# A change to a kernel

A Trainium2 kernel in raw Bass. Each change is traced through the code before it is run; then its result is given, and at the end why.

## The inputs

The reference program's inputs, by name, type and shape:

~~~text
x: float32 [16, 128, 128]
ctx_768: float32 [16, 77, 96]
mask_BxS_bk0: bool [16, 128]
g_xattn: float32 [2]
g_ffn: float32 [2]
L0_xattn_wq: float32 [128, 128]
L0_xattn_bq: float32 [128]
L0_xattn_wk: float32 [96, 128]
L0_xattn_bk: float32 [128]
L0_xattn_wv: float32 [96, 128]
L0_xattn_bv: float32 [128]
L0_xattn_wo: float32 [128, 128]
L0_xattn_bo: float32 [128]
L0_ffn_w1: float32 [8, 512, 128]
L0_ffn_w2: float32 [8, 128, 256]
L0_ffn_router_w: float32 [8, 128]
L1_xattn_Wq: float32 [128, 128]
L1_xattn_Wkv: float32 [256, 96]
L1_ffn_W_r: float32 [128, 128]
L1_ffn_W_k: float32 [128, 128]
L1_ffn_W_v: float32 [128, 128]
L1_ffn_mu_r: float32 [128]
L1_ffn_mu_k: float32 [128]
~~~

## The kernel

This version passes the check below. Parts that the changes do not touch are left out, as marked.

~~~python
from contextlib import ExitStack
import concourse.bass as bass
from concourse import mybir
F32 = mybir.dt.float32
F32R = mybir.dt.float32r
U8 = mybir.dt.uint8
ALU = mybir.AluOpType
ACT = mybir.ActivationFunctionType
AX = mybir.AxisListType
P = 128
KM = 64
KR = 16
LN_EPS = 1e-5
def flamingo_kernel(nc, x, ctx_768, mask_BxS_bk0, g_xattn, g_ffn, wq0, bq0, wk0, bk0, wv0, bv0, wo0, bo0,
                    w1, w2, router_w, wq1, wkv1, w_r, w_k, w_v, mu_r, mu_k, out):
    B, S, D = x.shape
    _, S2, DC = ctx_768.shape
    E, I2, _ = w1.shape
    I = I2 // 2
    H = 16
    DH = D // H
# ... lines 22 to 24 left out
    COLS = MAIN + REST
    CH = COLS // P
    RG = P // 32
    HG = H // RG
    CM = MAIN // P
    NQ = B // 4
    assert S == P and D == P and H * DH == P and 0 < NR <= KR and B % 4 == 0 and E == 8 and I == 2 * P
    with ExitStack() as ctx:
        def sb(name, shape, dt=F32, stack=ctx):
            return stack.enter_context(nc.sbuf_tensor(name, shape, dt))
        def sem(name, stack=ctx):
            return stack.enter_context(nc.semaphore(name))
        bank = [ctx.enter_context(nc.psum_tensor(f"bank{i}", [P, 512], F32)) for i in range(4)]
        scores_ps = ctx.enter_context(nc.psum_tensor("scores_ps", [P, 4 * 512], F32))
        def pbank(i):
            return bank[i][:, :] if i < 4 else scores_ps[:, (i - 4) * 512:(i - 3) * 512]
        xs = sb("xs", [P, B, D])
        mv = sb("mv", [P, B, 2])
        rstd = sb("rstd", [P, B])
# ... lines 44 to 48 left out
        ident = sb("ident", [P, P])
        tg = sb("tg", [P, 4])
        kT = sb("kT", [P, 2, B, S2])
        vc = sb("vc", [P, B, 2, 2, D])
# ... lines 53 to 55 left out
        wq0_sb = sb("wq0_sb", [P, D])
        bq_col = sb("bq_col", [P, 1])
        wo_tg = sb("wo_tg", [P, D])
        bias_bc = sb("bias_bc", [P, D])
        wq1T = sb("wq1T", [P, D])
        valid = sb("valid", [P, B])
        w_rT = sb("w_rT", [P, D])
        w_kT = sb("w_kT", [P, D])
        w_vT = sb("w_vT", [P, D])
        mus = sb("mus", [P, 4])
# ... lines 66 to 69 left out
        combT = sb("combT", [P, NQ, 512], F32R)
        w1h = sb("w1h", [P, E, I2], F32R)
        w1l = sb("w1l", [P, E, I2], F32R)
        w2h = sb("w2h", [P, E, 2, D], F32R)
        w2l = sb("w2l", [P, E, 2, D], F32R)
        x_loaded = [sem(f"x_loaded{q}") for q in range(NQ)]
        out_stored = sem("out_stored")
        def finish_stats(dve, stats_step):
            even, odd = bns[:, :, 0, :], bns[:, :, 1, :]
            dve.tensor_tensor(st[:, 0, :], even[:, :, 1], odd[:, :, 1], ALU.subtract).then_inc(stats_step, 1)
            dve.tensor_tensor(st[:, 1, :], even[:, :, 1], odd[:, :, 1], ALU.add).then_inc(stats_step, 1)
            dve.tensor_tensor(st[:, 2, :], even[:, :, 2], odd[:, :, 2], ALU.add).then_inc(stats_step, 1)
            dve.wait_ge(stats_step, 3)
            dve.tensor_scalar(mv[:, :, 0], st[:, 1, :], 0.5, None, ALU.mult).then_inc(stats_step, 1)
            dve.scalar_tensor_tensor(st[:, 0, :], st[:, 0, :], 0.25, st[:, 0, :], ALU.mult, ALU.mult
                                     ).then_inc(stats_step, 1)
            dve.wait_ge(stats_step, 5)
            dve.scalar_tensor_tensor(mv[:, :, 1], st[:, 2, :], 1.0 / D, st[:, 0, :], ALU.mult, ALU.add
                                     ).then_inc(stats_step, 1)
        def finish_rstd(pool, stats_step, eps_added):
            pool.wait_ge(stats_step, 6)
            pool.tensor_scalar(veps[:], mv[:, :, 1], LN_EPS, 1.0, ALU.add, ALU.mult).then_inc(eps_added, 1)
            pool.wait_ge(eps_added, 1)
            pool.tensor_tensor(rstd[:], veps[:], neg_half[:], ALU.pow)
# ... lines 94 to 97 left out
        pr = sb("pr", [P, 2, COLS])
        pT = sb("pT", [P, COLS])
        work = sb("work", [P, 4, 2, D])
        xn, xnT, qT, tmp = (work[:, i] for i in range(4))
# ... lines 102 to 109 left out
        with ExitStack() as su:
            yrep = sb("yrep", [DC, B, 2, P], stack=su)
            w1_sb = sb("w1_sb", [P, E, 4, P], stack=su)
            wk01 = sb("wk01", [DC, 2, D], stack=su)
            wv01 = sb("wv01", [DC, 2, D], stack=su)
            w2_sb = sb("w2_sb", [P, E, I], stack=su)
            wq1_sb = sb("wq1_sb", [P, D], stack=su)
            wkv_sb = sb("wkv_sb", [P, 2, DC], stack=su)
            ffn_sb = sb("ffn_sb", [P, 3, D], stack=su)
            router_sb = sb("router_sb", [E, D], stack=su)
            wo_sb = sb("wo_sb", [P, D], stack=su)
            bk_col = sb("bk_col", [P, 1], stack=su)
            bv_col = sb("bv_col", [P, 1], stack=su)
            bo_row = sb("bo_row", [1, D], stack=su)
            bo_tg = sb("bo_tg", [1, D], stack=su)
# ... lines 125 to 127 left out
            yT = pr[0:DC, 0, 0:B * S2].rearrange("p (b k) -> p b k", b=B)
# ... lines 129 to 148 left out
            k_done = sem("k_done", su)
            k_copied = sem("k_copied", su)
            v_done = sem("v_done", su)
# ... lines 152 to 162 left out
            with nc.Block() as block:
                @block.sync
                def _(sp):
                    sp.dma_start(y_sb, ctx_768.rearrange("b k c -> k b c")).then_inc(y_loaded, 16)
                    for dst, src in (
# ... lines 168 to 175 left out
                        (mus[:, 0:1], mu_r.rearrange("(d o) -> d o", o=1)),
                        (mus[:, 1:2], mu_k.rearrange("(d o) -> d o", o=1)),
                        (g_sb[:, 0:2], g_xattn.partition_broadcast(P)), (g_sb[:, 2:4], g_ffn.partition_broadcast(P)),
                    ):
                        sp.dma_start(dst, src).then_inc(small_loaded, 16)
                    for q in range(NQ):
                        sp.dma_start(xs[:, 4 * q:4 * q + 4, :], x_dram[:, 4 * q:4 * q + 4, :]).then_inc(x_loaded[q], 16)
# ... lines 183 to 188 left out
                def _(pool):
                    pool.memset(ident[:], 0.0).then_inc(zeroed, 1)
# ... lines 191 to 202 left out
                    pool.affine_select(out=ident[:], in_=ident[:], compare_op=ALU.not_equal, fill=1.0, base=0,
# ... lines 204 to 226 left out
                    pool.wait_ge(k_done, 6)
                    pool.memset(pr[:], 0.0)
                    finish_rstd(pool, stats_step, eps_added)
                @block.tensor
                def _(pe):
                    pe.wait_ge(ident_ready, 1)
                    pe.wait_ge(y_loaded, 16)
                    for n, group in enumerate(YG):
                        for i, b in enumerate(group):
                            mm = pe.transpose(pbank(n)[0:DC, i * S2:(i + 1) * S2], y_sb[:, b, :], ident[0:S2, 0:S2])
                        mm.then_inc(yT_done, 1)
                    pe.wait_ge(small_loaded, 16 * SMALL)
                    pe.wait_ge(mask_float, 1)
                    pe.transpose(pbank(3)[:, 0:128], wq1_sb[:], ident[:])
                    for i in range(2):
                        pe.transpose(pbank(3)[0:DC, 128 + 128 * i:256 + 128 * i], wkv_sb[:, i, :], ident[:])
                    pe.transpose(pbank(3)[:, 384:384 + B], mask_f, ident[0:B, 0:B])
                    pe.transpose(pbank(3)[:, 400:400 + E], router_sb[:], ident[0:E, 0:E]).then_inc(small_T, 1)
                    for i in range(3):
                        mm = pe.transpose(pbank(4)[:, 128 * i:128 * i + 128], ffn_sb[:, i, :], ident[:])
                    mm.then_inc(small_T, 1)
# ... lines 248 to 250 left out
                    for layer in range(2):
                        for group in YG:
# ... lines 253 to 255 left out
                            pe.matmul(pbank(5 + n % 3)[:, 0:w], wk01[:, layer, :],
                                      yT[:, group[0]:group[-1] + 1, :], start=True, stop=True).then_inc(k_done, 1)
                            n += 1
                    pe.wait_ge(yrep_ready, 2)
                    for b in range(B):
                        if b >= 2:
                            pe.wait_ge(v_copied_dve if b % 2 else v_copied_act, b // 2)
                        for part in range(2):
                            mm = pe.matmul(pbank(b % 2)[:, 256 * part:256 * part + 256], yrep[:, b, part, :],
                                           wv01[:], start=True, stop=True)
                        mm.then_inc(v_done, 1)
                    pe.wait_ge(scaled, 3)
                    pe.matmul(pbank(2)[:, 0:D], bv_bc, wo_tg[:], start=True, stop=False)
                    pe.matmul(pbank(2)[:, 0:D], ones_row[:], bo_tg[:], start=False, stop=True).then_inc(bias_done, 1)
                    n = 0
                    for pair in range(E // 2):
                        pe.wait_ge(w_loaded[pair], 32)
                        for g in range(3):
# ... lines 274 to 278 left out
                            for i in range(4):
                                src = (w1_sb[:, 2 * pair + g, i, :] if g < 2 else
                                       w2_sb[:, 2 * pair + i // 2, P * (i % 2):P * (i % 2) + P])
                                mm = pe.transpose(pbank(3 + n % 2)[:, P * i:P * i + P], src, ident[:])
                            mm.then_inc(wT_done, 1)
                            n += 1
                @block.scalar
                def _(act):
                    act.wait_ge(small_loaded, 16 * SMALL)
                    act.activation(tg[:], g_sb[:], ACT.Tanh).then_inc(tg_ready, 1)
                    for n, group in enumerate(YG):
                        act.wait_ge(yT_done, n + 1)
                        act.copy(yT[:, group[0]:group[-1] + 1, :],
                                 pbank(n)[0:DC, 0:len(group) * S2]).then_inc(yT_copied, 1)
                    act.wait_ge(small_T, 1)
                    act.copy(wk01[:, 1, :], pbank(3)[0:DC, 128:256]).then_inc(small_copied, 1)
                    act.copy(wv01[:, 1, :], pbank(3)[0:DC, 256:384]).then_inc(small_copied, 1)
                    act.copy(wq1T[:], pbank(3)[:, 0:128]).then_inc(small_copied, 1)
                    act.copy(valid[:], pbank(3)[:, 384:384 + B])
                    act.wait_ge(zeroed, 12)
                    act.copy(routerh[:, 0:E], pbank(3)[:, 400:400 + E]).then_inc(router_high, 1)
                    act.wait_ge(small_T, 2)
                    act.copy(w_rT[:], pbank(4)[:, 0:128])
                    act.copy(w_kT[:], pbank(4)[:, 128:256])
                    act.copy(w_vT[:], pbank(4)[:, 256:384]).then_inc(small_copied, 1)
                    n = 0
                    for layer in range(2):
                        for group in YG:
                            act.wait_ge(k_done, n + 1)
# ... lines 308 to 311 left out
                    for b in range(0, B, 2):
                        act.wait_ge(v_done, b + 1)
                        act.copy(vc[:, b].rearrange("p a l d -> p (a l d)"), pbank(0)).then_inc(v_copied_act, 1)
                    act.wait_ge(bias_done, 1)
                    act.copy(bias_bc[:], pbank(2)[:, 0:D])
                    for n in range(3 * E // 2):
                        pair, g = n // 3, n % 3
                        act.wait_ge(wT_done, n + 1)
                        act.copy(w1h[:, 2 * pair + g, :] if g < 2 else
# ... lines 321 to 323 left out
                def _(dve):
                    dve.wait_ge(small_loaded, 16 * SMALL)
                    dve.tensor_copy(mask_f, mask_u8[:]).then_inc(mask_float, 1)
                    dve.tensor_scalar(mus[:, 2:4], mus[:, 0:2], -1.0, 1.0, ALU.mult, ALU.add)
                    dve.wait_ge(tg_ready, 1)
                    dve.wait_ge(zeroed, 12)
                    dve.tensor_scalar(wo_tg[:], wo_sb[:], tg[:, 0:1], None, ALU.mult).then_inc(scaled, 1)
                    dve.tensor_scalar(bo_tg[:], bo_row[:], tg[0:1, 0:1], None, ALU.mult).then_inc(scaled, 1)
                    dve.tensor_scalar(bv_bc, ones_pp, bv_col[:, 0:1], None, ALU.mult).then_inc(scaled, 1)
# ... lines 333 to 340 left out
                    for b in range(B):
                        if b % 4 == 0:
                            dve.wait_ge(x_loaded[b // 4], 16)
                        if b % 2:
                            dve.wait_ge(v_done, b + 1)
                            dve.tensor_copy(vc[:, b].rearrange("p a l d -> p (a l d)"),
                                            pbank(1)).then_inc(v_copied_dve, 1)
                        dve.bn_stats(bns[:, b].rearrange("p a s -> p (a s)"), xs[:, b, :]).then_inc(stats, 1)
# ... lines 349 to 356 left out
        def attention(layer):
            with ExitStack() as at:
                def s_(name):
                    return sem(f"{name}{layer}", at)
                xn_ready = s_("xn_ready")
# ... lines 362 to 385 left out
                res_done = s_("res_done")
# ... lines 387 to 389 left out
                tile_xs = xs[:].rearrange("p (g u) d -> p g u d", u=2)
                tile_mv = mv[:].rearrange("p (g u) s -> p g u s", u=2)
                tile_bns = bns[:].rearrange("p (g u) a s -> p g u (a s)", u=2)
                tile_rstd = rstd[:].rearrange("p (g u) -> p g u", u=2)
# ... lines 394 to 397 left out
                o_ps, out_ps = bank[1][:, 0:P], bank[1][:, P:2 * P]
# ... lines 399 to 404 left out
                def pr_main(u):
                    return pr[:, u, 0:MAIN].rearrange("p (g h k) -> p g h k", g=RG, h=HG)
                def pr_rest(u):
                    return pr[:, u, MAIN:COLS].rearrange("p (g h k) -> p g h k", g=RG, h=HG)[:, :, :, 0:NR]
# ... lines 409 to 425 left out
                with nc.Block() as block:
                    @block.gpsimd
                    def _(pool):
                        def build_keys(g, u):
                            pool.tensor_tensor(
                                kbd[:, u, :].rearrange("p (h k) -> p h k", h=H),
                                tile_kT[:, g, u, :].unsqueeze(1).to_broadcast([P, H, S2]),
                                head_mask[:].unsqueeze(2).to_broadcast([P, H, S2]), ALU.mult).then_inc(kbd_ready, 1)
                        def body(g, u, t):
                            if stage(t, 3):
# ... lines 436 to 439 left out
                                pool.tensor_tensor(xt, xt, tmp[:, 1 - u, :], ALU.add).then_inc(res_done, 1)
                            if stage(t, 0):
                                if layer == 0:
                                    pool.wait_ge(xn_ready, t + 1)
                                    pool.tensor_tensor(tile_xs[:, g, u, :], tile_xs[:, g, u, :], bias_bc[:],
                                                       ALU.add).then_inc(bias_added, 1)
# ... lines 446 to 448 left out
                                pool.tensor_tensor(
                                    vbd[:, u, 0:CM * 32].rearrange("p (j a w) -> p j a w", j=RG, w=2 * DH)[:, :, 0:4:3, :],
                                    v[:, 0, :].rearrange("p (j a w) -> p j a w", j=RG, w=2 * DH),
                                    main_mask[:].unsqueeze(1).unsqueeze(1).to_broadcast([P, RG, 2, 2 * DH]), ALU.mult
                                ).then_inc(vbd_ready, 1)
                                pool.tensor_tensor(
                                    vbd[:, u, CM * 32:(CM + RG) * 32].rearrange("p (c h d) -> p c h d", c=2, h=8),
                                    v[:, 1, :].rearrange("p (c h d) -> p c h d", c=2, h=8),
                                    rest_mask[:].unsqueeze(1).unsqueeze(3).to_broadcast([P, 2, 8, DH]), ALU.mult
# ... lines 458 to 466 left out
                    def _(pe):
                        def transpose_chunks(u, n):
                            ps, c0, chunks = GROUPS[n]
                            for i, c in enumerate(chunks):
                                mm = pe.transpose(ps[:, c0 + P * i:c0 + P * i + P], pr[:, u, P * c:P * c + P], ident[:])
                            mm.then_inc(pT_done, 1)
                        def body(g, u, t):
                            if stage(t, 0):
                                pe.wait_ge(xn_ready, t + 1)
# ... lines 476 to 481 left out
                                pe.transpose(xn_ps, xn[:, u, :], ident[:]).then_inc(xnT_done, 1)
# ... lines 483 to 493 left out
                            if stage(t, 2):
# ... lines 495 to 505 left out
                                for n in range(3):
                                    pe.wait_ge(pT_ready, 3 * (t - 2) + n + 1)
                                    if n == 2 and layer == 0:
                                        pe.wait_ge(rx_ready, t - 1)
                                        pe.transpose(rT_ps, rx[:, u, :], ident[:]).then_inc(rT_done, 1)
                                    for j in range(RG):
                                        w = 2 * j + n if n < 2 else CM + j
                                        c = 4 * n + j if n < 2 else CM + j // 2
                                        mm = pe.matmul(o_ps[32 * j:32 * j + 32, :], vbd[:, u, 32 * w:32 * w + 32],
                                                       pT[:, P * c:P * c + P], start=(n == 0), stop=(n == 2))
                                mm.then_inc(pv_done, 1)
                            if stage(t, 0):
                                pe.wait_ge(q_ready, t + 1)
                                pe.wait_ge(kbd_ready, t + 1)
                                for r in range(RG):
                                    if r % 2 == 0 and stage(t, 1):
                                        pe.wait_ge(shifted, 3 * (t - 1) + 2 + r // 2)
                                    mm = pe.matmul(scores_ps[:, 512 * r:512 * r + HG * S2], qT[:, u, :],
                                                   kbd[:, u, HG * S2 * r:HG * S2 * (r + 1)], start=True, stop=True)
                                    if r % 2 == 1:
                                        mm.then_inc(scored, 1)
                            if stage(t, 2):
# ... lines 528 to 531 left out
                                else:
                                    pe.transpose(out_ps, oT[:, u, :], ident[:]).then_inc(out_done, 1)
                        slots(pe, body)
                    @block.scalar
                    def _(act):
                        def gather(t, n):
                            ps, c0, chunks = GROUPS[n]
                            act.wait_ge(pT_done, 3 * (t - 2) + n + 1)
                            act.copy(pT[:, 4 * P * n:4 * P * n + P * len(chunks)], ps[:, c0:c0 + P * len(chunks)]
                                     ).then_inc(pT_ready, 1)
                        def between(u, t):
                            if layer == 0:
                                act.wait_ge(rT_done, t - 1)
                                act.copy(rT[:, u, :], rT_ps).then_inc(rT_ready, 1)
                            else:
                                act.wait_ge(pv_done, t - 1)
                                act.copy(oT[:, u, :], o_ps).then_inc(oT_ready, 1)
                        def body(g, u, t):
                            if stage(t, 0):
                                act.wait_ge(xnT_done, t + 1)
                                act.copy(xnT[:, u, :], xn_ps).then_inc(xnT_ready, 1)
                            if stage(t, 3) and layer == 0:
                                act.wait_ge(out_done, t - 2)
                                if t_after(t, 5):
                                    act.wait_ge(res_done, t - 4)
                                act.copy(tmp[:, 1 - u, :], out_ps).then_inc(out_read, 1)
                            if stage(t, 2):
                                if stage(t, 3):
                                    act.wait_ge(pv_done, t - 2)
                                gather(t, 0)
# ... lines 562 to 565 left out
                            if stage(t, 2):
                                gather(t, 1)
                                gather(t, 2)
                            if stage(t, 1):
                                for n, part in enumerate(parts(1 - u)):
                                    act.wait_ge(shifted, 3 * (t - 1) + n + 1)
                                    act.activation(part, part, ACT.Exp, scale=SCALE).then_inc(exp_done, 1)
# ... lines 573 to 578 left out
                    def _(dve):
                        def normalise(g, u, t):
                            factor = tile_rstd if layer == 0 else tile_rstd_valid
                            dve.tensor_scalar(xn[:, u, :], tile_xs[:, g, u, :], tile_mv[:, g, u, 0:1],
                                              factor[:, g, u:u + 1], ALU.subtract, ALU.mult).then_inc(xn_ready, 1)
# ... lines 584 to 587 left out
                        def statistics(g, u, t):
                            dve.wait_ge(res_done, t - 2)
# ... lines 590 to 592 left out
                        def body(g, u, t):
# ... lines 594 to 596 left out
                            if stage(t, 2):
                                dve.wait_ge(part_sum, 2 * (t - 1))
                                dve.tensor_tensor(sm[:, u, :], smm[:, u, :], smr[:, u, :], ALU.add).then_inc(sum_ready, 1)
# ... lines 600 to 604 left out
                            if stage(t, 3):
                                if layer == 1:
                                    dve.wait_ge(out_done, t - 2)
                                    dve.wait_ge(rx_ready, t - 2)
                                    if t_after(t, 5):
                                        dve.wait_ge(res_done, t - 4)
                                    dve.tensor_tensor(tmp[:, v, :], out_ps, rx[:, v, :], ALU.mult).then_inc(out_read, 1)
                            if stage(t, 2):
# ... lines 613 to 615 left out
                                dve.tensor_scalar(rx[:, u, :].rearrange("p (h d) -> p h d", h=H),
                                                  rc[:, u, :].unsqueeze(2).to_broadcast([P, H, DH]),
                                                  1.0 if layer == 0 else tg[:, 1:2], None, ALU.mult
# ... lines 619 to 626 left out
                            if stage(t, -1) and stage(t, 0):
                                if stage(t, 1):
                                    dve.wait_ge(xnT_done, t)
                                normalise(g + u, v, t + 1)
                            if stage(t, 1):
                                dve.wait_ge(exp_done, 3 * (t - 1) + 1)
                                dve.tensor_reduce(smr[:, v, :].rearrange("p (g h) -> p g h", g=RG), pr_rest(v), AX.X,
                                                  ALU.add).then_inc(part_sum, 1)
                            if stage(t, 2) and layer == 0:
                                dve.wait_ge(pv_done, t - 1)
                                dve.wait_ge(rT_ready, t - 1)
                                dve.tensor_tensor(oT[:, u, :], o_ps, rT[:, u, :], ALU.mult).then_inc(oT_ready, 1)
                            if stage(t, 3):
                                statistics(g, u, t)
                            if stage(t, 1):
                                dve.wait_ge(exp_done, 3 * t)
                                dve.tensor_reduce(smm[:, v, :].rearrange("p (g h) -> p g h", g=RG), pr_main(v), AX.X,
                                                  ALU.add).then_inc(part_sum, 1)
                        if layer == 1:
                            dve.tensor_tensor(rstd_valid[:], rstd[:], valid[:], ALU.mult).then_inc(factor_ready, 1)
                            dve.wait_ge(factor_ready, 1)
                        normalise(0, 0, 0)
# ... lines 649 to 652 left out
        with ExitStack() as mo:
# ... lines 654 to 659 left out
            xTh = sb("xTh", [P, NQ, 512], F32R, stack=mo)
            xTl = sb("xTl", [P, NQ, 512], F32R, stack=mo)
# ... lines 662 to 676 left out
            xn_ready = sem("m_xn_ready", mo)
            xT_done = sem("m_xT_done", mo)
# ... lines 679 to 698 left out
            res_done = sem("m_res_done", mo)
# ... lines 700 to 704 left out
            q_xs = xs[:].rearrange("p (q i) d -> p q i d", i=4)
            q_mv = mv[:].rearrange("p (q i) s -> p q i s", i=4)
            q_rstd = rstd[:].rearrange("p (q i) -> p q i", i=4)
# ... lines 708 to 712 left out
            def program(eng, unit, prepare, finish):
# ... lines 714 to 717 left out
                with eng.Fori(0, NQ - 1) as q:
# ... lines 719 to 721 left out
                    for j in range(HEAD):
# ... lines 723 to 725 left out
                        finish(q, j)
                for j in range(HEAD, UNITS):
                    unit(NQ - 1, j, (NQ - 1) * UNITS + j)
                for j in range(HEAD):
                    finish(NQ - 1, j)
            with nc.Block() as block:
                @block.tensor
                def _(pe):
                    def inner(q, j, n):
# ... lines 735 to 739 left out
                        for ps, off in ((gate_ps(j), half * P), (up_ps(j), I + half * P)):
# ... lines 741 to 743 left out
                            mm = pe.matmul(ps, wh, xTh[:, q, :], start=False, stop=True)
                        mm.then_inc(h_done, 1)
# ... lines 746 to 769 left out
                    def prepare(g, piece):
                        if piece == 1:
                            pe.wait_ge(xn_ready, 4 * g + 4)
                            if not isinstance(g, int):
                                pe.wait_ge(res_done, g - 1)
                            for i in range(4):
                                mm = pe.transpose(col_ps[:, P * i:P * i + P], xm[:, i, :], ident[:])
                            mm.then_inc(xT_done, 1)
# ... lines 778 to 785 left out
                        if piece == 4:
                            pe.wait_ge(lgT_ready, g + 1)
                            for i in range(4):
                                mm = pe.transpose(col_ps[:, P * i:P * i + P], lgT[:, P * i:P * i + P], ident[:])
                            mm.then_inc(routed, 1)
                        if piece == 9:
                            pe.wait_ge(comb_ready, g + 1)
                            for i in range(4):
                                mm = pe.transpose(row_ps[0:2 * E, P * i:P * i + P], comb2[:, i, :], ident[:])
                            mm.then_inc(combT_done, 1)
                    def finish(q, j):
                        if isinstance(q, int) and j < LAG:
                            outer(q, UNITS - LAG + j, q * UNITS + UNITS - LAG + j)
                        if j == 4:
                            pe.wait_ge(oT_ready, q + 1)
                            pe.wait_ge(route_step, STEPS * q + STEPS)
                            for i in range(4):
                                mm = pe.transpose(col_ps[:, P * i:P * i + P], om[:, P * i:P * i + P], ident[:])
                            mm.then_inc(o_done, 1)
                    program(pe, unit, prepare, finish)
                @block.scalar
                def _(act):
                    def high(j, n):
# ... lines 809 to 811 left out
                        act.copy(yh[:, j % 4, :], yv[:, j % 2, :]).then_inc(y_high, 1)
# ... lines 813 to 817 left out
                    def prepare(g, piece):
                        if piece == 1:
                            act.wait_ge(xT_done, g + 1)
                            act.copy(xTh[:, g, :], col_ps).then_inc(xT_high, 1)
                        if piece == 3:
                            act.wait_ge(lgT_done, g + 1)
                            act.copy(lgT[:], row_ps).then_inc(lgT_ready, 1)
# ... lines 825 to 827 left out
                        if piece == 9:
                            act.wait_ge(combT_done, g + 1)
                            act.copy(combT[0:2 * E, g, :], row_ps[0:2 * E, :]).then_inc(combT_ready, 1)
                    def finish(q, j):
                        if isinstance(q, int) and j == 0:
                            high(UNITS - 1, q * UNITS + UNITS - 1)
                        if j == 2:
                            act.wait_ge(down_done, q * UNITS + UNITS)
                            act.copy(om, mo_ps).then_inc(oT_ready, 1)
                    program(act, unit, prepare, finish)
                @block.gpsimd
                def _(pool):
                    def unit(q, j, n):
                        pool.wait_ge(y_high, n + 1)
                        pool.tensor_tensor(yl[:, j % 4, :], yv[:, j % 2, :], yh[:, j % 4, :].bitcast(F32),
                                           ALU.subtract).then_inc(y_low, 1)
                    def nothing(*_):
                        pass
                    program(pool, unit, nothing, nothing)
                    finish_rstd(pool, stats_step, eps_added)
                @block.vector
                def _(dve):
                    def unit(q, j, n):
                        u = j % 2
                        dve.wait_ge(silu_done, n + 1)
                        dve.tensor_tensor(au[:, u, :], sg[:, u, :], up_ps(j), ALU.mult).then_inc(up_done, 1)
                        dve.wait_ge(up_done, n + 1)
                        dve.wait_ge(weight_spread, q * E + j // 2 + 1)
                        if not (isinstance(n, int) and n < 2):
                            dve.wait_ge(y_low, n - 1)
                        dve.tensor_tensor(yv[:, u, :], au[:, u, :], cb_ps, ALU.mult).then_inc(y_done, 1)
                    def prepare(g, piece):
                        def step(k, ins):
                            ins.then_inc(route_step, 1)
                            dve.wait_ge(route_step, STEPS * g + k)
                        mine = lg[:].unsqueeze(3).to_broadcast([P, 4, E, E])
                        other = lg[:].unsqueeze(2).to_broadcast([P, 4, E, E])
                        if piece == 0:
                            for i in range(4):
                                dve.tensor_scalar(xm[:, i, :], q_xs[:, g, i, :], q_mv[:, g, i, 0:1],
                                                  q_rstd[:, g, i:i + 1], ALU.subtract, ALU.mult).then_inc(xn_ready, 1)
                        if piece == 2:
                            dve.wait_ge(xT_high, g + 1)
                            dve.tensor_tensor(xTl[:, g, :], col_ps, xTh[:, g, :].bitcast(F32), ALU.subtract
                                              ).then_inc(xT_low, 1)
                        if piece == 5:
                            dve.wait_ge(routed, g + 1)
                            step(1, dve.tensor_copy(lg[:], col_ps.rearrange("p (i e) -> p i e", i=4)[:, :, 0:E]))
                            step(2, dve.tensor_reduce(lm[:], lg[:], AX.X, ALU.max))
                            step(3, dve.tensor_tensor(ex[:], lg[:], lm[:].unsqueeze(2).to_broadcast([P, 4, E]),
                                                      ALU.subtract))
                        if piece == 6:
                            dve.tensor_tensor(gt[:], other, mine, ALU.is_gt)
                            step(4, dve.tensor_tensor(ge[:], other, mine, ALU.is_equal))
                            step(5, dve.tensor_tensor(ge[:], ge[:], tri[:].unsqueeze(1).to_broadcast([P, 4, E, E]),
                                                      ALU.mult))
                        if piece == 7:
                            step(6, dve.tensor_tensor(gt[:], gt[:], ge[:], ALU.add))
                            step(7, dve.tensor_reduce(rank[:], gt[:], AX.X, ALU.add))
                            step(8, dve.tensor_scalar(rank[:], rank[:], 2.0, tg[:, 2:3], ALU.is_lt, ALU.mult))
                            dve.wait_ge(exp_ready, g + 1)
                            step(9, dve.tensor_reduce(es[:], ex[:], AX.X, ALU.add))
                        if piece == 8:
                            step(10, dve.reciprocal(er[:], es[:]))
                            step(11, dve.tensor_tensor(comb[:], ex[:], er[:].unsqueeze(2).to_broadcast([P, 4, E]),
                                                       ALU.mult))
                            step(12, dve.tensor_tensor(comb[:], comb[:], rank[:], ALU.mult))
                            step(13, dve.tensor_copy(comb2[:, :, 0:E].bitcast(F32R), comb[:]))
                            dve.tensor_tensor(comb2[:, :, E:2 * E], comb[:], comb2[:, :, 0:E], ALU.subtract
                                              ).then_inc(comb_ready, 1)
                    def finish(q, j):
                        if j == 5:
                            dve.wait_ge(o_done, q + 1)
                            dve.tensor_tensor(q_xs[:, q], q_xs[:, q], col_ps.rearrange("p (i d) -> p i d", i=4),
                                              ALU.add).then_inc(res_done, 1)
                            dve.wait_ge(res_done, q + 1)
                            dve.wait_ge(silu_done, UNITS)
                            for i in range(4):
                                dve.bn_stats(q_bns[:, q, i, :], q_xs[:, q, i, :]).then_inc(stats, 1)
                    program(dve, unit, prepare, finish)
                    dve.wait_ge(stats, B)
# ... lines 909 to 920 stand in the diff
            ov = sb("ov", [P, 2, 512], stack=ff)
# ... lines 922 to 1043 stand in the diff
                        sp.wait_ge(res_done, n + 1)
                        sp.dma_start(out_dram[:, 4 * n:4 * n + 4, :], xs[:, 4 * n:4 * n + 4, :]).then_inc(out_stored, 16)
                    sp.wait_ge(out_stored, 16 * NQ)
_INS = ['x', 'ctx_768', 'mask_BxS_bk0', 'g_xattn', 'g_ffn', 'L0_xattn_wq', 'L0_xattn_bq', 'L0_xattn_wk',
        'L0_xattn_bk', 'L0_xattn_wv', 'L0_xattn_bv', 'L0_xattn_wo', 'L0_xattn_bo', 'L0_ffn_w1', 'L0_ffn_w2',
        'L0_ffn_router_w', 'L1_xattn_Wq', 'L1_xattn_Wkv', 'L1_ffn_W_r', 'L1_ffn_W_k', 'L1_ffn_W_v', 'L1_ffn_mu_r',
        'L1_ffn_mu_k']
def kernel(**inputs):
    import numpy as _np
    import concourse.bacc as _bacc
    from concourse import mybir as _mybir
    from concourse.bass_utils import run_bass_kernel_spmd as _run
    nc = _bacc.Bacc("TRN2", target_bir_lowering=False, num_devices=1)
    arrays, args = {}, []
    for name in _INS:
        a = _np.ascontiguousarray(inputs[name])
        arrays[f"in_{name}_dram"] = a
        args.append(nc.dram_tensor(f"in_{name}_dram", a.shape, _mybir.dt.from_np(a.dtype), kind="ExternalInput").ap())
    shape = inputs["x"].shape
    out = nc.dram_tensor("out_dram", shape, _mybir.dt.float32, kind="ExternalOutput").ap()
    flamingo_kernel(nc, *args, out)
    r = _run(nc, [arrays], core_ids=[0])
    return r.results[0]["out_dram"]
~~~

## The check

Each version is built for the chip and then run in the instruction-level simulator with its race detector on. The run must end, and the outputs must be finite and agree with the reference within bounds. A version can fail by a data race, a semaphore race, a deadlock, NaN or inf, wrong values, a read of memory that it has not written, or a refusal by the build. The simulator fills memory that was never written with NaN and refuses most reads of bytes that still belong to an earlier tile.

## Change 1, to the kernel above

~~~diff
--- before.py
+++ after.py
@@ -909,12 +909,11 @@
                     finish_stats(dve, stats_step)
         attention(1)
         with ExitStack() as ff:
-            xn = sb("xn_f", [P, 2, 4, D], stack=ff)
-            xT = sb("xT_f", [P, 2, 4, P + 1], stack=ff)
-            pr = sb("prev_r", [P, 2, 512], stack=ff)
-            pk = sb("prev_k", [P, 2, 512], stack=ff)
+            xn_f = sb("xn_f", [P, 2, 4, D], stack=ff)
+            prev_k = sb("prev_k", [P, 2, 4, P], stack=ff)
+            prev_r = sb("prev_r", [P, 2, 4, P], stack=ff)
+            xk = sb("xk", [P, 2, 512], stack=ff)
             xr = sb("xr", [P, 2, 512], stack=ff)
-            xk = sb("xk", [P, 2, 512], stack=ff)
             rs = sb("rs", [P, 2, 512], stack=ff)
             kr = sb("kr", [P, 2, 512], stack=ff)
             kk = sb("kk", [P, 2, 512], stack=ff)
@@ -922,122 +921,137 @@
             cleared = sem("f_cleared", ff)
             xn_ready = sem("f_xn_ready", ff)
             xT_done = sem("f_xT_done", ff)
-            xT_ready = sem("f_xT_ready", ff)
             prev_ready = sem("f_prev_ready", ff)
             mix_ready = sem("f_mix_ready", ff)
-            rk_done = sem("f_rk_done", ff)
-            r_ready = sem("f_r_ready", ff)
+            k_done = sem("f_k_done", ff)
+            r_done = sem("f_r_done", ff)
             relu_ready = sem("f_relu_ready", ff)
+            sigmoid_ready = sem("f_sigmoid_ready", ff)
             kk_ready = sem("f_kk_ready", ff)
             v_done = sem("f_v_done", ff)
             ov_ready = sem("f_ov_ready", ff)
             o_done = sem("f_o_done", ff)
             res_done = sem("f_res_done", ff)
+            xT_ps, k_ps, r_ps = (lambda n: pbank(n % 2)), (lambda n: pbank(2 + n % 2)), (lambda n: pbank(4 + n % 2))
+            v_ps, o_ps = pbank(6), pbank(7)
             with nc.Block() as block:
                 @block.gpsimd
                 def _(pool):
-                    pool.memset(xT[:, :, :, 0:1], 0.0).then_inc(cleared, 1)
+                    pool.memset(prev_k[:, :, :, 0:1], 0.0).then_inc(cleared, 1)
+                    pool.memset(prev_r[:, :, :, 0:1], 0.0).then_inc(cleared, 1)
                 @block.vector
                 def _(dve):
-                    def mix(n):
-                        u = n % 2
+                    def normalise(n):
                         if n >= 2:
                             dve.wait_ge(xT_done, n - 1)
                         for i in range(4):
                             b = 4 * n + i
-                            dve.tensor_scalar(xn[:, u, i, :], xs[:, b, :], mv[:, b, 0:1], rstd[:, b:b + 1],
+                            dve.tensor_scalar(xn_f[:, n % 2, i, :], xs[:, b, :], mv[:, b, 0:1], rstd[:, b:b + 1],
                                               ALU.subtract, ALU.mult).then_inc(xn_ready, 1)
-                        cur, prev = xT[:, u, :, 1:P + 1], xT[:, u, :, 0:P]
-                        dve.wait_ge(xT_ready, n + 1)
-                        dve.wait_ge(cleared, 1)
-                        for dst, col in ((pr, 2), (pk, 3)):
-                            dve.tensor_scalar(dst[:, u, :].rearrange("p (i t) -> p i t", i=4), prev,
-                                              mus[:, col:col + 1], None, ALU.mult).then_inc(prev_ready, 1)
-                        dve.wait_ge(prev_ready, 2 * n + 2)
-                        if n >= 2:
-                            dve.wait_ge(rk_done, 2 * (n - 1))
-                        for dst, add, col in ((xr, pr, 0), (xk, pk, 1)):
-                            dve.scalar_tensor_tensor(dst[:, u, :].rearrange("p (i t) -> p i t", i=4), cur,
-                                                     mus[:, col:col + 1],
-                                                     add[:, u, :].rearrange("p (i t) -> p i t", i=4),
+                    def mix(n):
+                        u = n % 2
+                        for i, (dst, add, mu) in enumerate(((xk, prev_k, mus[:, 1:2]), (xr, prev_r, mus[:, 0:1]))):
+                            dve.wait_ge(prev_ready, 2 * n + i + 1)
+                            if n >= 2:
+                                dve.wait_ge((k_done, r_done)[i], n - 1)
+                            dve.scalar_tensor_tensor(dst[:, u, :], xT_ps(n), mu, add[:, u].rearrange("p i t -> p (i t)"),
                                                      ALU.mult, ALU.add).then_inc(mix_ready, 1)
                     def square(n):
                         u = n % 2
                         dve.wait_ge(relu_ready, n + 1)
                         if n >= 2:
                             dve.wait_ge(v_done, n - 1)
-                        dve.tensor_tensor(kk[:, u, :], kr[:, u, :], pbank(4 + u), ALU.mult).then_inc(kk_ready, 1)
-                    def finish(n):
+                        dve.tensor_tensor(kk[:, u, :], kr[:, u, :], k_ps(n), ALU.mult).then_inc(kk_ready, 1)
+                    def gate(n):
                         u = n % 2
                         dve.wait_ge(v_done, n + 1)
-                        dve.wait_ge(r_ready, n + 1)
+                        dve.wait_ge(sigmoid_ready, n + 1)
                         if n >= 2:
                             dve.wait_ge(o_done, n - 1)
-                        dve.scalar_tensor_tensor(ov[:, u, :], pbank(6 + u), tg[:, 3:4], rs[:, u, :],
-                                                 ALU.mult, ALU.mult).then_inc(ov_ready, 1)
+                        dve.scalar_tensor_tensor(ov[:, u, :], v_ps, tg[:, 3:4], rs[:, u, :], ALU.mult, ALU.mult
+                                                 ).then_inc(ov_ready, 1)
+                    def residual(n):
                         dve.wait_ge(o_done, n + 1)
                         xq = xs[:, 4 * n:4 * n + 4, :]
-                        dve.tensor_tensor(xq, xq, pbank(u).rearrange("p (i d) -> p i d", i=4), ALU.add
+                        dve.tensor_tensor(xq, xq, o_ps.rearrange("p (i d) -> p i d", i=4), ALU.add
                                           ).then_inc(res_done, 1)
-                    mix(0)
-                    for n in range(NQ):
+                    normalise(0)
+                    for n in range(NQ + 1):
+                        if n < NQ:
+                            mix(n)
                         if n + 1 < NQ:
-                            mix(n + 1)
-                        square(n)
-                        finish(n)
+                            normalise(n + 1)
+                        if n >= 1:
+                            gate(n - 1)
+                        if n < NQ:
+                            square(n)
+                        if n >= 1:
+                            residual(n - 1)
                 @block.tensor
                 def _(pe):
-                    def first(n):
+                    def transpose_in(n):
+                        pe.wait_ge(xn_ready, 4 * n + 4)
+                        if n >= 2:
+                            pe.wait_ge(mix_ready, 2 * n - 2)
+                        for i in range(4):
+                            mm = pe.transpose(xT_ps(n)[:, P * i:P * i + P], xn_f[:, n % 2, i, :], ident[:])
+                        mm.then_inc(xT_done, 1)
+                    def features(n):
                         u = n % 2
+                        pe.wait_ge(mix_ready, 2 * n + 1)
                         if n >= 2:
-                            pe.wait_ge(res_done, n - 1)
-                        for i in range(4):
-                            pe.wait_ge(xn_ready, 4 * n + i + 1)
-                            mm = pe.transpose(pbank(u)[:, P * i:P * i + P], xn[:, u, i, :], ident[:])
-                        mm.then_inc(xT_done, 1)
+                            pe.wait_ge(kk_ready, n - 1)
+                        pe.matmul(k_ps(n), w_kT[:], xk[:, u, :], start=True, stop=True).then_inc(k_done, 1)
                         pe.wait_ge(mix_ready, 2 * n + 2)
                         if n >= 2:
-                            pe.wait_ge(r_ready, n - 1)
-                        pe.matmul(pbank(2 + u), w_rT[:], xr[:, u, :], start=True, stop=True).then_inc(rk_done, 1)
-                        if n >= 2:
-                            pe.wait_ge(kk_ready, n - 1)
-                        pe.matmul(pbank(4 + u), w_kT[:], xk[:, u, :], start=True, stop=True).then_inc(rk_done, 1)
-                    def second(n):
-                        u = n % 2
+                            pe.wait_ge(sigmoid_ready, n - 1)
+                        pe.matmul(r_ps(n), w_rT[:], xr[:, u, :], start=True, stop=True).then_inc(r_done, 1)
+                    def values(n):
                         pe.wait_ge(kk_ready, n + 1)
-                        if n >= 2:
-                            pe.wait_ge(ov_ready, n - 1)
-                        pe.matmul(pbank(6 + u), w_vT[:], kk[:, u, :], start=True, stop=True).then_inc(v_done, 1)
+                        if n >= 1:
+                            pe.wait_ge(ov_ready, n)
+                        pe.matmul(v_ps, w_vT[:], kk[:, n % 2, :], start=True, stop=True).then_inc(v_done, 1)
+                    def transpose_out(n):
                         pe.wait_ge(ov_ready, n + 1)
-                        pe.wait_ge(xT_ready, n + 1)
+                        if n >= 1:
+                            pe.wait_ge(res_done, n)
                         for i in range(4):
-                            mm = pe.transpose(pbank(u)[:, P * i:P * i + P], ov[:, u, P * i:P * i + P], ident[:])
+                            mm = pe.transpose(o_ps[:, P * i:P * i + P], ov[:, n % 2, P * i:P * i + P], ident[:])
                         mm.then_inc(o_done, 1)
-                    first(0)
-                    for n in range(NQ):
+                    transpose_in(0)
+                    for n in range(NQ + 1):
+                        if n < NQ:
+                            features(n)
                         if n + 1 < NQ:
-                            first(n + 1)
-                        second(n)
+                            transpose_in(n + 1)
+                        if n >= 1:
+                            transpose_out(n - 1)
+                        if n < NQ:
+                            values(n)
                 @block.scalar
                 def _(act):
-                    def gather(n):
-                        u = n % 2
+                    def before(n):
                         act.wait_ge(xT_done, n + 1)
+                        act.wait_ge(cleared, 2)
                         if n >= 2:
-                            act.wait_ge(mix_ready, 2 * (n - 1))
-                        act.copy(xT[:, u, :, 1:P + 1], pbank(u).rearrange("p (i t) -> p i t", i=4)
-                                 ).then_inc(xT_ready, 1)
-                    gather(0)
+                            act.wait_ge(mix_ready, 2 * n - 2)
+                        for dst, col in ((prev_k, 3), (prev_r, 2)):
+                            act.activation(dst[:, n % 2, :, 1:P],
+                                           xT_ps(n).rearrange("p (i t) -> p i t", i=4)[:, :, 0:P - 1], ACT.Copy,
+                                           scale=mus[:, col:col + 1]).then_inc(prev_ready, 1)
+                    before(0)
                     for n in range(NQ):
                         u = n % 2
-                        if n + 1 < NQ:
-                            gather(n + 1)
-                        act.wait_ge(rk_done, 2 * n + 2)
+                        act.wait_ge(k_done, n + 1)
                         if n >= 2:
                             act.wait_ge(kk_ready, n - 1)
+                        act.activation(kr[:, u, :], k_ps(n), ACT.Relu).then_inc(relu_ready, 1)
+                        if n + 1 < NQ:
+                            before(n + 1)
+                        act.wait_ge(r_done, n + 1)
+                        if n >= 2:
                             act.wait_ge(ov_ready, n - 1)
-                        act.activation(kr[:, u, :], pbank(4 + u), ACT.Relu).then_inc(relu_ready, 1)
-                        act.activation(rs[:, u, :], pbank(2 + u), ACT.Sigmoid).then_inc(r_ready, 1)
+                        act.activation(rs[:, u, :], r_ps(n), ACT.Sigmoid).then_inc(sigmoid_ready, 1)
                 @block.sync
                 def _(sp):
                     for n in range(NQ):
~~~

### Trace

1. The diff, hunk by hunk.
 - Allocations: `xT`, `pr`, `pk` go. `xn_f`, `prev_k`, `prev_r` come, the last two [P,2,4,128]. `xk`, `xr` change places.
 - Semaphores: `xT_ready`, `rk_done`, `r_ready` go; `k_done`, `r_done`, `sigmoid_ready` come.
 - Banks: `xT_ps` 0/1, `k_ps` 2/3, `r_ps` 4/5, `v_ps` 6, `o_ps` 7.
 - Pool: two memsets of column 0, `cleared` to 2.
 - Vector: `normalise`, `mix`, `square`, `gate`, `residual` over `range(NQ + 1)`.
 - Tensor: `transpose_in`, `features`, `values`, `transpose_out`.
 - Scalar: `before` writes the scaled, shifted tiles straight from `xT_ps`, then Relu and Sigmoid.

2. Space and names. The old four tiles took 4096 + 4128 + 4096 + 4096 bytes per partition; the new three take 12288, so usage falls by 4128. Three semaphores leave and three arrive. Rebinding `k_done` or `xn_ready` does not touch the earlier closures, since their blocks were traced before. Space closes.

3. Arithmetic. Is the token shift preserved? `mus[:, 2:4]` is 1 - `mus[:, 0:2]`, with mu_r in column 0 and mu_k in column 1. `((prev_k, 3), (prev_r, 2))` scales by 1 - mu_k and 1 - mu_r. `mix` pairs `xk` with `mus[:, 1:2]` and `xr` with `mus[:, 0:1]`, as the old columns did. Columns 1:128 take source columns 0:127 in each batch, and column 0 of every batch is zeroed. The four [P,127] rows match in shape, so the values agree.

4. Who writes column 0 before `mix` reads it? Pool raises `cleared` to 2, and `act.wait_ge(cleared, 2)` stands before the increments of `prev_ready`. `dve.wait_ge(prev_ready, 2 * n + i + 1)` inherits that order. Both slots are cleared and later trips write only `1:P`, so the zeros persist.

5. Operand legality. `mix` has one PSUM tensor input, one SBUF tensor input and a [P,1] SBUF scalar, within the one-PSUM-input limit. `ACT.Copy` takes `scale=mus[:, col:col + 1]`; the Trainium skill on ScalarE allows a per-partition scale operand. `square` and `gate` each have one PSUM input, and `residual` reads SBUF and bank 7. Pool touches SBUF only. Each matmul writes 512 fp32, one bank. No illegal operand is found.

6. Reuse of `xT_ps` and `xn_f`. For n=2, `pe.wait_ge(mix_ready, 2)` covers both reads of `mix(0)`; the second waited for `prev_ready` 2, which covers both Scalar reads. Bank 0 is free. `normalise(2)` waits for `xT_done` 1, so `xn_f` slot 0 has been read. For n=3 the values are `mix_ready` 4 and `xT_done` 2, which are trips 0 and 1.

7. Reuse of `prev_*`, `xk`, `xr`. `before(2)` waits for `mix_ready` 2. `mix(2)` waits for `k_done` 1, then `r_done` 1, before rewriting each slot. The indices pair as (k_done, xk) and (r_done, xr). Closed.

8. Reuse of k and r banks. `features(2)` waits for `kk_ready` 1 before bank 2; `square(0)` had waited for `relu_ready` 1, so both readers are done. It waits for `sigmoid_ready` 1 before bank 4. Relu(2) waits for `kk_ready` 1 before rewriting `kr` slot 0. Sigmoid(2) waits for `ov_ready` 1, so `gate(0)` has read `rs` slot 0.

9. Single banks 6 and 7. `values(1)` waits for `ov_ready` 1, the completion of `gate(0)`. `transpose_out(1)` waits for `res_done` 1, the completion of `residual(0)`. `kk` slot 0 is rewritten after `v_done` 1 and `ov` slot 0 after `o_done` 1. No write meets a live read.

10. Does the new order deadlock? Trip 0: Vector does normalise(0), mix(0), normalise(1), square(0). Tensor does transpose_in(0), features(0), transpose_in(1), values(0). Scalar does before(0), Relu(0), before(1), Sigmoid(0). mix(0) gets `prev_ready` 1 and 2, features(0) gives `k_done` 1, and square(0) gets `relu_ready` 1.
 Trip 1: mix(1) gets `prev_ready` 3 and 4, and normalise(2) needs `xT_done` 1. gate(0) has `v_done` 1 and `sigmoid_ready` 1. Tensor runs features(1), transpose_in(2), then transpose_out(0) on `ov_ready` 1. square(1) needs only Relu(1), which needs `k_done` 2. residual(0) gets `o_done` 1.
 Middle trip 2: gate(1) needs `v_done` 2, from values(1) on `kk_ready` 2 and `ov_ready` 1; transpose_out(1) then has `res_done` 1.
 Last trip n=NQ: gate(NQ-1), transpose_out(NQ-1) with `res_done` NQ-1 already given, then residual(NQ-1). `res_done` ends at NQ, as the store loop needs. No cycle.

11. Semaphore ownership. `prev_ready` is raised only by Scalar, `mix_ready` only by Vector, and `k_done` and `r_done` only by Tensor. Pool's two increments of `cleared` are awaited only at 2. No wait can be met by a different engine's increment.

12. Can two engines be in one PSUM bank at once? Take n=0, bank 0. Scalar issues `prev_k` from `xT_ps(0)` and raises `prev_ready` to 1; with no wait between, it issues `prev_r` from `xT_ps(0)`, which raises it to 2. Vector's first `mix` instruction waits only for `2 * 0 + 0 + 1` = 1 and reads all 512 columns of bank 0. Nothing orders that read against Scalar's `prev_r` read. Both cover all four quadrants, and both become ready at the same event.

13. Does a later wait close it? The wait for `prev_ready` 2 stands after Vector's first read, so it orders only the `xr` instruction. `mix_ready` holds back `before(n + 2)`, not the second activation of `before(n)`. The pair recurs at n=1 with `prev_ready` 3 and 4 on bank 1, and at each later n. The Trainium skill on PSUM states that a ScalarE read and a VectorE read of one bank × quadrant collide, reads against reads included, and return wrong data. The removed form had Scalar alone read bank `u` for the shift, with Vector using the SBUF copy, so the exposure is new.

14. Other banks under the same test. Bank 2/3: Relu finishes before `square`, through `relu_ready`. Bank 4/5 has only Scalar as reader, and banks 6 and 7 only Vector. Tensor writes are fenced as in steps 6, 8 and 9. Only banks 0 and 1 are exposed.

15. Weighing. Arithmetic, slot reuse, operand rules and progress close. The one fault is the unordered Scalar and Vector reads of `xT_ps(n)` from the first group on. As plain memory accesses two reads do not race, so a detector that ignores read pairs would let it through; as a bank access it is a conflict. The forecast is a PSUM bank conflict at the first `mix`, held with moderate confidence.

Verdict before the run: it fails with a data race (chance of passing: 45 in 100).

### Result

The version failed with a data race.

~~~text
PsumBankConflict: PSUM bank conflict (core 0): DVE READ(bank0) and the earlier Activation READ(bank0) both use PSUM bank 0, partitions 0-31, and nothing orders them: the earlier instruction is Activation instruction #493 and engine DVE is only synchronized with Activation instructions through #492.
Prior Instruction I-4289 : ACT Activation out=[dt.float32@prev_r_set+1:[[1024, 128], [128, 4], [1, 127]]] in=[dt.float32@bank0_set:[[512, 128], [128, 4], [1, 127]], 0, dt.float32@mus_set+2:[[4, 128], [1, 1]], 0] func=ActivationFunctionType.Copy  update:S[f_prev_ready]++1
Current Instruction I-4141 : DVE TensorScalarPtr wait:S[f_prev_ready]>=1 out=[dt.float32@xk_set:[[1024, 128], [1, 512]]] in=[dt.float32@bank0_set:[[512, 128], [1, 512]], dt.float32@mus_set+1:[[4, 128], [1, 1]], dt.float32@prev_k_set:[[1024, 128], [1, 512]]] op0=AluOpType.mult reverse0=False op1=AluOpType.add reverse1=False apply_transpose=False is_tensor_scalar_addr=False is_scalar_tensor_tensor=True is_tensor_tensor_scan=False negate_second_output=False  update:S[f_mix_ready]++1
~~~

## Trying a fix

Step 12 found it: DVE I-4141 is the `xk` half of `mix(0)`, released at `prev_ready` 1; Activation #493, I-4289, is the `prev_r` read that raises it to 2, while DVE is synchronized only through #492. Both `mix` reads need count `2 * n + 2`.

~~~diff
--- before.py
+++ after.py
@@ -952,5 +952,5 @@
                         u = n % 2
                         for i, (dst, add, mu) in enumerate(((xk, prev_k, mus[:, 1:2]), (xr, prev_r, mus[:, 0:1]))):
-                            dve.wait_ge(prev_ready, 2 * n + i + 1)
+                            dve.wait_ge(prev_ready, 2 * n + 2)
                             if n >= 2:
                                 dve.wait_ge((k_done, r_done)[i], n - 1)
~~~

Count `2 * n + 2` puts both Scalar reads of `xT_ps(n)` before Vector's first read, on either bank. Scalar needs nothing from `mix(n)` to finish `before(n)`, only `mix(n - 2)`, so no cycle appears. No tile or semaphore is added. The other banks have ordered users by steps 8, 9 and 14. What remains is a fault that the early stop hid, such as a bank pair or a wrong value later on; a pass is expected. Chance of passing: 92 in 100.

The patched version passed the check.

The pass confirms the ordering of the two `xT_ps(n)` reads and progress under it; the patched version was not run on a chip. The patch cures the fault and gives up only the overlap of the first `mix` read with the second Scalar read. The forecast's "only `mix(n - 2)`" is false: `before(n)` for n >= 1 also stands behind Relu(n-1), which needs the first half of `mix(n - 1)`, and its wait for `xT_done` stands behind `features(n - 1)`, which needs both halves. That still makes no cycle, since `mix(n - 1)` needs nothing from `before(n)`.

## Why change 1 failed

The deciding rule is in the message and in the skill page on PSUM: two engines may not use one bank × quadrant at once, reads against reads included.

Before the change, Scalar's one copy moved the bank to SBUF, and Vector's mixing waited for `xT_ready` and read that copy.

A chip would be exposed too: such overlapping reads raise `PSUM_COLLISION`. Whether these two overlap on a chip is not run.

The trace in hindsight. The forecast was right. Step 12 decided it, and step 13 rightly found that no later wait closes the pair. Only step 12's closing words, "at the same event", are loose: I-4289 shows no wait, so the `prev_r` read needs only its turn in Scalar's queue, while Vector's read waits for `prev_ready` 1.

Step 15's open doubt, that a detector might ignore read pairs, is settled: the message reports READ against READ. The pass of the patched version also leaves no further fault that this check finds in what steps 3 to 11 cover.

To carry over. When a change lets a second engine read a PSUM bank directly, check that every access by one engine to a bank × quadrant is ordered, in either direction, against every access by the other, reads against reads included. A wait for the instruction that produced an operand does not order a read that the other engine issues after it.
